# A change to a kernel

A Trainium2 kernel in raw Bass for eight cores. Each change is traced through the code before it is run; then its result is given, and at the end why.

## The inputs

From the reference program:

~~~python
kernel_name = 'mk_recurrent_d1_jaxref_1024_739be9'
~~~

The reference program's inputs, by name, type and shape, before any split over the cores:

~~~text
L0_attn_x: float32 [16, 4096, 1024]
L0_attn_time_decay: float32 [1024]
L0_attn_time_first: float32 [1024]
L0_attn_time_mix_k: float32 [1, 1, 1024]
L0_attn_time_mix_v: float32 [1, 1, 1024]
L0_attn_time_mix_r: float32 [1, 1, 1024]
L0_attn_Wk: float32 [1024, 1024]
L0_attn_Wv: float32 [1024, 1024]
L0_attn_Wr: float32 [1024, 1024]
L0_attn_Wo: float32 [1024, 1024]
L0_ffn_W_fc: float32 [4096, 1024]
L0_ffn_b_fc: float32 [4096]
L0_ffn_A_fc: float32 [16, 1024]
L0_ffn_B_fc: float32 [4096, 16]
L0_ffn_W_proj: float32 [1024, 4096]
L0_ffn_b_proj: float32 [1024]
L0_ffn_A_proj: float32 [16, 4096]
L0_ffn_B_proj: float32 [1024, 16]
~~~

## The kernel

This version passes the check below. Parts that the changes do not touch are left out, as marked.

~~~python
import numpy as np
import ml_dtypes
import concourse.bass as bass
import concourse.mybir as mybir
from concourse.bass_utils import run_bass_kernel_spmd
from contextlib import ExitStack
F32 = mybir.dt.float32
BF16 = mybir.dt.bfloat16
AF = mybir.ActivationFunctionType
ALU = mybir.AluOpType
AX = mybir.AxisListType
BF = ml_dtypes.bfloat16
C = 1024
CB = 8
FF = 4096
FB = 32
R = 16
TC = 512
NCH = 16
NCORE = 8
ROWS = 2 * 4096
XW = TC + 2
NSLAB = 56
RING = 8
MAGIC = 12582912.0
CAP = float(2 ** 40)
A_LEN = 50
def use_mid(i):
    return A_LEN * i + (8 if i == 0 else 0)
def use_r(i, db):
    return A_LEN * i + db + (0 if i == 0 else 1)
def use_fc(i, fb):
    return A_LEN * i + 9 + fb
def use_mid2(i):
    return A_LEN * i + 41
def use_pj(i, g):
    return A_LEN * i + 42 + g
def slab_r(i, db):
    return NSLAB * i + db
def slab_fc(i, fb):
    return NSLAB * i + 8 + 6 * (fb // 4) + fb % 4 + (2 if i == 0 else 0)
def slab_k(i, db):
    return NSLAB * i + 8 + 6 * db + (0 if i == 0 else 4)
def slab_v(i, db):
    return slab_k(i, db) + 1
def is_cast(n):
    if n < NSLAB:
        return n < 8 or (n - 8) % 6 < 2
    return n < NSLAB + 8 or (n < 2 * NSLAB and (n - NSLAB - 8) % 6 >= 4)
def is_rounded(n):
    return n < NSLAB and not is_cast(n)
def is_kept(n):
    return is_rounded(n) or (n >= NSLAB and is_cast(n))
def landed(n):
    return 16 * sum(1 for m in range(n % RING, n + 1, RING)
                    if is_cast(m) == is_cast(n) and not is_rounded(m))
def kept(n):
    return 16 * sum(1 for m in range(n % RING, n, RING) if is_kept(m))
FC_REST = [fb for fb in range(FB) if fb % 4]
FC_AT = [24 + fb // 4 if fb % 4 == 0 else FC_REST.index(fb) for fb in range(FB)]
PJ_AT = [16, 17, 18, 19] + list(range(16)) + list(range(20, 32))
def build_nc():
    nc = bass.Bass("TRN2", target_bir_lowering=False,
                   dynamic_dma_scratch_size=2048)
    def din(name, shape, dt=F32):
        return nc.dram_tensor(name, shape, dt, kind="ExternalInput").ap()
    xd = din("xd", [ROWS, C])
    xt = din("xt", [NCH * C, TC])
    y = nc.dram_tensor("y", [ROWS, C], F32, kind="ExternalOutput").ap()
# ... lines 70 to 78 left out
    def scratch(name, shape):
        return nc.dram_tensor(name, shape, BF16, kind="Internal").ap()
    tok = nc.dram_tensor("tok", [4, TC], F32, kind="Internal").ap()
    wk_s = scratch("wk_s", [C, C]); wv_s = scratch("wv_s", [C, C])
    wr_s = scratch("wr_s", [C, C]); wfc_s = scratch("wfc_s", [FF, C])
    with ExitStack() as ctx:
        def sb(name, shape, dt=F32):
            return ctx.enter_context(nc.sbuf_tensor(name, shape, dt))
# ... lines 87 to 90 left out
        with nc.sbuf_tensor("first", [128, 2048], F32) as staged:
# ... lines 92 to 106 left out
        s_eyef = sb("s_eyef", [128, 128])
# ... lines 108 to 112 left out
        vw = sb("vw", [128, 8])
        pm = sb("pm", [128, 24])
        am = sb("am", [128, 2])
        scl = sb("scl", [128, 8])
        cst = sb("cst", [128, 2])
        st = sb("st", [128, 48])
        mv = sb("mv", [128, 8])
        rs = sb("rs", [128, 4])
        car = sb("car", [128, 24])
        bt = sb("bt", [128, 8])
        bh = sb("bh", [128, 24], BF16)
        with nc.sbuf_tensor("stg", [128, 32 * 1024], F32) as staged:
            stg = staged
        xld = sb("xld", [128, 2048])
        xnn = sb("xnn", [128, 4096], BF16)
        wo = sb("wo", [128, CB * 1024], BF16)
        wpj = sb("wpj", [128, FB * 1024], BF16)
        h = sb("h", [128, FB * 512], BF16)
        xres, gt = xg[:, 0:1536], xg[:, 1536:2560]
        terms_f = xr[:, :].bitcast(F32)
        e1, ab, ee = terms_f[:, 0:512], terms_f[:, 512:1536], terms_f[:, 1536:2048]
        xraw = xnn[:, :].bitcast(F32)
        def place(n, count=1):
            return stg[:, n * 1024:(n + count) * 1024]
        transit = xg[:, 0:2048]
# ... lines 138 to 140 left out
                    xv[:, :].bitcast(F32), terms_f, transit])
        PA = ctx.enter_context(nc.psum_tensor("PA", [128, 2048], F32))
        PK = ctx.enter_context(nc.psum_tensor("PK", [128, 1024], F32))
        PV = ctx.enter_context(nc.psum_tensor("PV", [128, 1024], F32))
        def sem(name):
            return ctx.enter_context(nc.semaphore("sem_" + name))
        pe_small = sem("pe_small"); pe_T = sem("pe_T")
        pe_mid = sem("pe_mid"); pe_w = sem("pe_w"); pe_fc = sem("pe_fc")
        pe_mid2 = sem("pe_mid2"); pe_pj = sem("pe_pj"); pe_o = sem("pe_o")
        a_A = sem("a_A"); a_T = sem("a_T"); a_ew = sem("a_ew"); a_q = sem("a_q"); a_fq = sem("a_fq")
        a_lv = sem("a_lv"); a_rs = sem("a_rs")
        a_a = sem("a_a"); a_b = sem("a_b"); a_e = sem("a_e")
        a_ln = sem("a_ln"); a_rd = sem("a_rd")
        v_const = sem("v_const"); v_vw = sem("v_vw")
        v_pm = sem("v_pm"); v_pmx = sem("v_pmx"); v_am = sem("v_am"); v_sc = sem("v_sc")
# ... lines 156 to 170 left out
        q_xt = [sem(f"q_xt{s}") for s in range(4)]
# ... lines 172 to 178 left out
        N_SMALL = 5
        ALONE = (3, 7, 11, 15)
        MOVED = {41: 1, 42: -1}
        def bank_a(n):
            if n >= A_LEN:
                n += MOVED.get(n % A_LEN, 0)
            return PA[:, (n % 4) * 512:(n % 4 + 1) * 512]
        def bank_k(db):
            return PK[:, (db % 2) * 512:(db % 2 + 1) * 512]
        def bank_v(db):
            return PV[:, (db % 2) * 512:(db % 2 + 1) * 512]
        def bank_t(tb):
            return bank_k(tb).bitcast(BF16)
        def slot(n):
            return ring[:, (n % RING) * 1024:(n % RING + 1) * 1024]
        tmk, tmv, tmr = vec[:, 16:24], vec[:, 24:32], vec[:, 32:40]
        xn3 = xn_ct[:, :].rearrange("p (cb t) -> p cb t", t=XW)
        ext3 = ext[:, :].rearrange("p (a t) -> p a t", t=513)
        car3 = car[:, :].rearrange("p (db a) -> p db a", a=3)
        mv3 = mv[:, :].rearrange("p (t two) -> p t two", two=2)
        oe, qe, pe_ = ext[:, 0:513], ext[:, 513:1026], ext[:, 1026:1539]
        with nc.Block() as block:
            @block.tensor
            def _(e):
                def open_a(n):
                    if n >= A_LEN and n % A_LEN in (41, 42, 45):
                        e.wait_ge(a_A, n - 3 + {41: 1, 42: -1, 45: 1}[n % A_LEN])
                    elif n >= 4:
                        e.wait_ge(a_A, n - 3)
                    return bank_a(n)
                def slab(n):
                    if is_rounded(n):
                        e.wait_ge(v_fq, 4 * ((n - 8) // 6) + (n - 8) % 6 - 1)
                    else:
                        e.wait_ge((q_cs if is_cast(n) else q_sl)[n % RING], landed(n))
                    return slot(n)
                def turn(c, tb):
                    e.wait_ge(v_xn, 4 * c + tb + 1)
                    if tb >= 2:
                        e.wait_ge(a_T, 4 * c + tb - 1)
                    elif c > 0:
                        e.wait_ge(v_e1, 8 * (c - 1) + 7 + tb)
                    for cb in range(CB):
                        t = e.transpose(bank_t(tb)[:, cb * 128:(cb + 1) * 128],
                                        xnn[:, tb * 1024 + cb * 128:
                                            tb * 1024 + (cb + 1) * 128], s_eyeb[:, :])
                    t.then_inc(pe_T, 1)
                def product(dst, w, rhs, width, off, done):
                    for cb in range(CB):
                        o = cb * width + off
                        t = e.matmul(dst, w[:, cb * 128:(cb + 1) * 128],
                                     rhs[:, o:o + 512], start=(cb == 0), stop=(cb == 7))
                    t.then_inc(done, 1)
                def middle(i):
                    p = open_a(use_mid(i))
                    for cb in range(CB):
                        if i == 1 and cb == 0:
                            e.wait_ge(a_T, 8)
                        if i > 1:
                            e.wait_ge(v_xt, 8 * (i - 2) + cb + 1)
                        o = cb * XW + 2
                        t = e.matmul(p, afc[:, cb * 128:(cb + 1) * 128],
                                     xn_ct[:, o:o + 512], start=(cb == 0), stop=(cb == 7))
                    t.then_inc(pe_mid, 1)
                def receive(i):
                    e.wait_ge(v_mr, 8 * (i + 1))
                    for db in range(8):
                        p = open_a(use_r(i, db))
                        product(p, slab(slab_r(i, db)), xr, 512, 0, pe_w)
                def key_value(i, db):
                    if db == 0:
                        e.wait_ge(v_mv, 8 * (i + 1))
                    if i == 0 and db == 1:
                        e.wait_ge(v_scale, 1)
                    if db >= 2 or i > 0:
                        e.wait_ge(v_e1, 8 * i + db - 1)
                    product(bank_k(db), slab(slab_k(i, db)), xk, 512, 0, pe_w)
                    if db >= 2:
                        e.wait_ge(v_bv, 8 * i + db - 1)
                    elif i > 0:
                        e.wait_ge(v_sg, 8 * (i - 1) + 7 + db)
                    product(bank_v(db), slab(slab_v(i, db)), xv, 512, 0, pe_w)
                def expand(i, db):
                    for fb in range(4 * db, 4 * db + 4):
                        p = open_a(use_fc(i, fb))
                        w = slab(slab_fc(i, fb))
                        for cb in range(CB):
                            o = cb * XW + 2
                            t = e.matmul(p, w[:, cb * 128:(cb + 1) * 128],
                                         xn_ct[:, o:o + 512], start=(cb == 0), stop=False)
                        t.then_inc(pe_w, 1)
                    if db == 0:
                        e.wait_ge(a_A, use_mid(i) + 1)
                    for j in range(4):
                        t = e.matmul(bank_a(use_fc(i, 4 * db + j)),
                                     bfc[32 * j:32 * j + 32, db * 128:(db + 1) * 128],
                                     mid[32 * j:32 * j + 32, :], start=False, stop=True,
                                     tile_position=(32 * j, 0))
                    t.then_inc(pe_fc, 1)
                def project(i, g):
                    tb, half = g // 2, g % 2
                    p = open_a(use_pj(i, g))
                    for fb in range(FB):
                        if g == 0 and fb >= 28:
                            e.wait_ge(a_A, use_fc(i, fb) + 1)
                        o = fb * 1024 + half * 512
                        e.matmul(p, h[:, fb * 512 + tb * 128:fb * 512 + (tb + 1) * 128],
                                 wpj[:, o:o + 512], start=(fb == 0), stop=False)
                def project_end(i, g):
# ... lines 288 to 292 left out
                    e.matmul(bank_a(use_pj(i, g)), mid2[:, tb * 128:(tb + 1) * 128],
                             bpj[:, half * 512:(half + 1) * 512],
                             start=False, stop=True).then_inc(pe_pj, 1)
                def project_first():
                    for g in range(3):
# ... lines 298 to 305 left out
                                     h[:, fb * 512 + tb * 128:fb * 512 + (tb + 1) * 128],
                                     wpj[:, o:o + 512], start=(fb == 0), stop=False)
                def magnitude(m):
                    if m == 1:
                        e.wait_ge(v_e1, 8)
                        e.wait_ge(v_bv, 8)
                    e.wait_ge(v_pmx, m + 1)
                    e.transpose(PK[0:1, 512:640], am[:, 0:1], s_eyef[:, :]
                                ).then_inc(pe_small, 1)
                    e.wait_ge(v_am, m + 1)
                    e.matmul(PV[:, 512:513], s_ones[:, :], am[0:1, 1:2],
                             start=True, stop=True).then_inc(pe_small, 1)
                def middle2(i):
                    p = open_a(use_mid2(i))
                    if i == 0:
                        e.wait_ge(a_A, use_fc(i, FB - 1) + 1)
                    for fb in range(FB):
                        j = fb % 4
                        t = e.matmul(p[32 * j:32 * j + 32, :], apj[:, fb * 32:(fb + 1) * 32],
                                     h[:, fb * 512:(fb + 1) * 512],
                                     start=(fb < 4), stop=(fb >= FB - 4),
                                     tile_position=(0, 32 * j))
                    t.then_inc(pe_mid2, 1)
# ... lines 329 to 371 left out
                for i in range(1, NCH):
                    middle(i)
                    receive(i)
                    for db in range(8):
                        expand(i, db)
                        key_value(i, db)
                    project(i, 0)
                    middle2(i)
                    project(i, 1)
                    project_end(i, 0)
                    project_end(i, 1)
                    output(i, 0)
                    output(i, 1)
# ... lines 385 to 389 left out
            def _(e):
                def tokens(c, tb):
                    if c == 0 and tb >= 2:
                        return first[:, (tb - 2) * 1024:(tb - 1) * 1024]
                    return xld[:, tb % 2 * 1024:(tb % 2 + 1) * 1024]
                def stats(c, tb):
                    m = 4 * c + tb
                    s = tb % 2
                    e.wait_ge(q_x[s], 16 * (m // 2 + 1))
                    if c > 0:
                        e.wait_ge(v_ag, m - 3)
                    for half in range(2):
                        e.bn_stats(st[:, tb * 12 + half * 6:tb * 12 + half * 6 + 6],
                                   tokens(c, tb)[:, half * 512:half * 512 + 512]
                                   ).then_inc(v_st, 1)
                    if c > 0:
                        if c <= 2:
                            e.wait_ge(v_xn, m - 3)
                        else:
                            e.wait_ge(q_tok, 32 * (c - 2))
                        e.wait_ge(a_lv, 2 * c - 2 + tb // 2 + 1)
                    e.wait_ge(v_st, 2 * m + 2)
                    e.bn_aggr(mv[:, 2 * tb:2 * tb + 2], st[:, tb * 12:tb * 12 + 12]
                              ).then_inc(v_ag, 1)
                def normalise(c, tb):
                    m = 4 * c + tb
                    e.wait_ge(a_rs, 2 * c + tb // 2 + 1)
                    e.wait_ge(v_ag, m + 1)
                    if c == 1:
                        e.wait_ge(v_fq, 6)
# ... lines 420 to 423 left out
                def previous(c):
                    if c % 8 == 0:
                        e.memset(xn3[:, :, 1:2], 0.0).then_inc(v_pv, 1)
                    else:
                        e.wait_ge(v_mv, 8 * c)
                        e.tensor_copy(xn3[:, :, 1:2], xn3[:, :, 513:514]
                                      ).then_inc(v_pv, 1)
                def spread(c, cb):
                    k = 8 * (c - 2) + cb
                    raw = xraw[:, cb % 4 * 512:(cb % 4 + 1) * 512]
                    e.wait_ge(q_xt[cb % 4], 16 * (2 * (c - 2) + cb // 4 + 1))
                    if cb == 0:
                        e.wait_ge(q_mb, 32 * (c - 1))
                        e.wait_ge(pe_fc, 8 * c)
                        e.wait_ge(v_pv, c + 1)
                    e.tensor_tensor(raw, raw, mb[:, :], ALU.subtract).then_inc(v_xs, 1)
                    e.wait_ge(v_xs, k + 1)
                    e.tensor_tensor(xn_ct[:, cb * XW + 2:cb * XW + 514], raw, rb[:, :],
                                    ALU.mult).then_inc(v_xt, 1)
                def mix(c, cb):
                    k = 8 * c + cb
                    o = cb * XW
                    now, ago = xn_ct[:, o + 2:o + 514], xn_ct[:, o + 1:o + 513]
                    d = num if cb % 2 == 0 else den
                    if c > 1:
                        e.wait_ge(v_xt, 8 * (c - 2) + cb + 1)
                    elif cb == 0:
                        e.wait_ge(a_T, 4 * (c + 1))
                    if cb == 0:
                        e.wait_ge(v_pv, c + 1)
                        if c > 0:
                            e.wait_ge(v_rw, 8 * c)
                        if c == 1:
                            e.wait_ge(v_qd, 16)
                    if k >= 2:
                        e.wait_ge(v_mv, k - 1)
                    e.tensor_tensor(d[:, :], now, ago, ALU.subtract).then_inc(v_d, 1)
                    e.wait_ge(v_d, k + 1)
                    e.scalar_tensor_tensor(xr[:, cb * 512:(cb + 1) * 512], d[:, :],
                                           tmr[:, cb:cb + 1], ago, ALU.mult, ALU.add
                                           ).then_inc(v_mr, 1)
                    e.scalar_tensor_tensor(xk[:, cb * 512:(cb + 1) * 512], d[:, :],
                                           tmk[:, cb:cb + 1], ago, ALU.mult, ALU.add
                                           ).then_inc(v_mk, 1)
                    e.scalar_tensor_tensor(xv[:, cb * 512:(cb + 1) * 512], d[:, :],
                                           tmv[:, cb:cb + 1], ago, ALU.mult, ALU.add
                                           ).then_inc(v_mv, 1)
                def wkv_front(i, db):
                    k = 8 * i + db
                    if k > 0:
                        e.wait_ge(v_num, k)
                        e.wait_ge(v_co, k)
                    if db == 0:
                        e.wait_ge(v_car, i // 8 + 1)
                    e.tensor_copy(ext3[:, :, 0:1], car3[:, db:db + 1, :].rearrange(
                        "p one a -> p a one")).then_inc(v_ci, 1)
                    e.wait_ge(v_ci, k + 1)
                    e.wait_ge(pe_w, slab_k(i, db) + 1)
                    if i % 8 == 0:
                        e.tensor_scalar(oe[:, 0:1], bank_k(db)[:, 0:1],
                                        vec[:, 8 + db:9 + db], None, ALU.add
                                        ).then_inc(v_o0, 1)
                        e.wait_ge(v_o0, 8 * (i // 8) + db + 1)
                    e.tensor_tensor_scan(oe[:, 1:513], vw[:, db:db + 1].broadcast_to([128, 512]),
                                         bank_k(db), oe[:, 0:1], ALU.add, ALU.max
                                         ).then_inc(v_o, 1)
                    e.wait_ge(v_o, k + 1)
                    e.tensor_tensor(e1[:, :], bank_k(db), oe[:, 0:512], ALU.subtract
                                    ).then_inc(v_e1, 1)
                def wkv_back(i, db):
                    k = 8 * i + db
                    e.wait_ge(a_b, k + 1)
                    e.tensor_scalar(ab[:, :], ab[:, :], 1.0, None, ALU.min
                                    ).then_inc(v_ab, 1)
                    e.wait_ge(v_ab, k + 1)
                    e.tensor_tensor_scan(qe[:, 1:513], ab[:, 0:512], ab[:, 512:1024],
                                         qe[:, 0:1], ALU.mult, ALU.add).then_inc(v_q, 1)
                    e.wait_ge(a_e, k + 1)
                    e.wait_ge(pe_w, slab_v(i, db) + 1)
                    if db > 0:
                        e.wait_ge(v_rw, k)
                    e.scalar_tensor_tensor(num[:, :], ee[:, :], CAP, bank_v(db),
                                           ALU.min, ALU.mult).then_inc(v_n1, 1)
                    e.wait_ge(v_q, k + 1)
                    e.scalar_tensor_tensor(den[:, :], ee[:, :], CAP, qe[:, 0:512],
                                           ALU.min, ALU.add).then_inc(v_den, 1)
                    e.tensor_tensor(ab[:, 512:1024], ab[:, 512:1024], bank_v(db), ALU.mult
                                    ).then_inc(v_bv, 1)
                    e.wait_ge(v_bv, k + 1)
                    e.tensor_tensor_scan(pe_[:, 1:513], ab[:, 0:512], ab[:, 512:1024],
                                         pe_[:, 0:1], ALU.mult, ALU.add).then_inc(v_p, 1)
                    e.wait_ge(v_p, k + 1)
                    e.tensor_copy(car3[:, db:db + 1, :].rearrange("p one a -> p a one"),
                                  ext3[:, :, 512:513]).then_inc(v_co, 1)
                    e.wait_ge(v_n1, k + 1)
                    e.tensor_tensor(num[:, :], num[:, :], pe_[:, 0:512], ALU.add
                                    ).then_inc(v_num, 1)
                def wkv_tail(i, db):
                    k = 8 * i + db
                    e.wait_ge(a_rd, k + 1)
                    e.wait_ge(v_num, k + 1)
                    e.tensor_tensor(num[:, :], num[:, :], den[:, :], ALU.mult
                                    ).then_inc(v_t1, 1)
                    e.wait_ge(v_t1, k + 1)
                    e.wait_ge(a_A, use_r(i, db) + 1)
                    e.tensor_tensor(sr[:, db * 512:(db + 1) * 512], num[:, :],
                                    sr[:, db * 512:(db + 1) * 512], ALU.mult
                                    ).then_inc(v_rw, 1)
                def final(i, g):
                    n = 8 * i + g
                    s, gs = n % 3, g % 2
                    gate = gt[:, gs * 512:(gs + 1) * 512]
                    rest = xres[:, s * 512:(s + 1) * 512]
                    e.wait_ge(a_A, use_pj(i, g) + 1)
                    e.wait_ge(pe_o, n + 1)
                    e.tensor_tensor(gate, gate, bank_v(g), ALU.mult).then_inc(v_sg, 1)
                    e.wait_ge(v_sg, n + 1)
                    e.wait_ge(q_xr[s], 16 * (n // 3 + 1))
                    e.tensor_tensor(rest, rest, gate, ALU.add).then_inc(v_y, 1)
# ... lines 543 to 552 left out
                def largest(s, at, count):
                    e.tensor_reduce(pm[:, s:s + 1], place(at, count), AX.X, ALU.max,
                                    apply_absolute_value=True).then_inc(v_pm, 1)
                def largest_fc(s):
                    e.wait_ge(q_stg[s], 16)
                    largest(s, 4 * s, 4)
                def largest_proj(s):
                    e.wait_ge(q_pj[s - 1], 16)
                    if s == 1:
                        largest(13 + s, 4, 2)
                    else:
                        largest(13 + s, 3 * s, 3)
                def largest_transit(t):
                    e.wait_ge(q_tr, 16 * (t + 1))
                    e.tensor_reduce(pm[:, 8 + t:9 + t], transit, AX.X, ALU.max,
                                    apply_absolute_value=True).then_inc(v_tr, 1)
                def scale(m):
                    if m == 0:
                        e.wait_ge(v_pm, 8)
                        e.tensor_reduce(am[:, 0:1], pm[:, 0:8], AX.X, ALU.max
                                        ).then_inc(v_pmx, 1)
                    else:
                        e.wait_ge(v_pm, 15)
                        e.wait_ge(v_tr, 6)
                        e.wait_ge(pe_small, 2)
                        e.tensor_reduce(am[:, 0:1], pm[:, 8:21], AX.X, ALU.max
                                        ).then_inc(v_pmx, 1)
                    e.wait_ge(pe_small, 2 * m + 1)
                    e.tensor_reduce(am[0:1, 1:2], PK[0:1, 512:640], AX.X, ALU.max
                                    ).then_inc(v_am, 1)
                    e.wait_ge(pe_small, 2 * m + 2)
                    e.tensor_scalar(scl[:, 3 * m:3 * m + 1], PV[:, 512:513], 1.0 / 127.0,
                                    None, ALU.mult).then_inc(v_scale, 1)
                    e.wait_ge(v_scale, m + 1)
                    e.reciprocal(scl[:, 3 * m + 1:3 * m + 2], scl[:, 3 * m:3 * m + 1]
                                 ).then_inc(v_inv, 1)
                    e.wait_ge(v_inv, m + 1)
                    e.tensor_scalar(scl[:, 3 * m + 2:3 * m + 3],
                                    scl[:, 3 * m + 1:3 * m + 2], 2.0, None, ALU.mult
                                    ).then_inc(v_sc, 1)
                def round_fc(fb):
                    n = slab_fc(0, fb)
                    e.wait_ge(a_fq, fb + 1)
                    e.wait_ge(pe_w, n - RING + 1)
                    if kept(n) > 0:
                        e.wait_ge(q_st[n % RING], kept(n))
                    e.tensor_scalar(slot(n), place(FC_AT[fb]), MAGIC, 127.0,
                                    ALU.subtract, ALU.min).then_inc(v_fq, 1)
# ... lines 601 to 633 left out
                for s in range(8):
# ... lines 635 to 645 left out
                    if s == 6:
                        normalise(1, 2)
                        normalise(1, 3)
                    if s < 7:
                        for fb in range(4 * s + 4, 4 * s + 8):
                            round_fc(fb)
                    if s < 6:
                        largest_transit(s)
                    if s >= 2:
                        largest_proj(s - 1)
                    if s == 1:
                        stats(1, 0)
                        stats(1, 1)
                    if s == 4:
                        stats(1, 2)
                        stats(1, 3)
                wkv_tail(0, 7)
                largest_proj(7)
                scale(1)
                split_bias()
                for j in range(16):
                    round_proj(j)
                for g in range(8):
# ... lines 669 to 672 left out
                for i in range(1, NCH):
                    ahead = i + 1 < NCH
                    if i % 8 == 0:
                        e.wait_ge(v_co, 8 * i)
                        e.memset(car[:, :], 0.0).then_inc(v_car, 1)
                    if ahead:
                        stats(i + 1, 0)
                        stats(i + 1, 1)
                    for db in range(8):
                        wkv_front(i, db)
                        if db > 0:
                            wkv_tail(i, db - 1)
                        wkv_back(i, db)
                        if ahead and db == 1:
                            previous(i + 1)
                            stats(i + 1, 2)
                            stats(i + 1, 3)
                    wkv_tail(i, 7)
                    for g in range(8):
                        if ahead and g == 0:
                            for cb in range(4):
                                spread(i + 1, cb)
                                mix(i + 1, cb)
                        final(i, g)
                        if ahead and g in (1, 2):
                            for cb in (2 * g + 2, 2 * g + 3):
                                spread(i + 1, cb)
                                mix(i + 1, cb)
            @block.scalar
            def _(e):
                def deviation(c, pair):
                    lo = 2 * pair
                    e.wait_ge(v_ag, 4 * c + lo + 2)
                    if 0 < c <= 2:
                        e.wait_ge(v_xn, 4 * (c - 1) + lo + 2)
                    elif c > 2:
                        e.wait_ge(q_tok, 32 * (c - 2))
                    e.activation(out=rs[:, lo:lo + 2],
                                 in_=mv3[:, lo:lo + 2, 1:2].rearrange("p t one -> p (t one)"),
                                 func=AF.Ln, bias=cst[:, 0:1]).then_inc(a_lv, 1)
                    e.wait_ge(a_lv, 2 * c + pair + 1)
                    e.activation(out=rs[:, lo:lo + 2], in_=rs[:, lo:lo + 2], func=AF.Exp,
                                 scale=-0.5).then_inc(a_rs, 1)
                def turned(c, tb):
                    e.wait_ge(pe_T, 4 * c + tb + 1)
                    if tb == 0 and c > 0:
                        e.wait_ge(pe_fc, 8 * c)
                        e.wait_ge(v_pv, c + 1)
                    e.copy(xn3[:, :, 2 + tb * 128:2 + (tb + 1) * 128],
                           bank_t(tb).rearrange("p (cb t) -> p cb t", t=128)
                           ).then_inc(a_T, 1)
                def inverse(i, db):
                    k = 8 * i + db
                    e.wait_ge(v_den, k + 1)
                    e.activation(out=den[:, :], in_=den[:, :], func=AF.Ln
                                 ).then_inc(a_ln, 1)
                    e.wait_ge(a_ln, k + 1)
                    e.activation(out=den[:, :], in_=den[:, :], func=AF.Exp, scale=-1.0
                                 ).then_inc(a_rd, 1)
                def terms(i, db):
                    k = 8 * i + db
                    e.wait_ge(v_e1, k + 1)
                    e.activation(out=ab[:, 0:512], in_=e1[:, :], func=AF.Exp, scale=-1.0,
                                 bias=vw[:, db:db + 1]).then_inc(a_a, 1)
                    e.activation(out=ab[:, 512:1024], in_=e1[:, :], func=AF.Exp,
                                 bias=ew[:, db:db + 1]).then_inc(a_b, 1)
                    e.activation(out=ee[:, :], in_=e1[:, :], func=AF.Exp,
                                 bias=vec[:, 8 + db:9 + db]).then_inc(a_e, 1)
                def gate(i, g):
                    n = use_pj(i, g)
                    e.wait_ge(pe_pj, 8 * i + g + 1)
                    if 8 * i + g >= 2:
                        e.wait_ge(v_y, 8 * i + g - 1)
                    e.activation(out=gt[:, (g % 2) * 512:(g % 2 + 1) * 512], in_=bank_a(n),
                                 func=AF.Silu, scale=scl[:, 3:4]).then_inc(a_A, 1)
# ... lines 748 to 754 left out
                def sigmoid(i, db):
                    e.wait_ge(pe_w, slab_r(i, db) + 1)
                    if i > 0 and db == 0:
                        e.wait_ge(pe_o, 8 * i)
                    e.activation(out=sr[:, db * 512:(db + 1) * 512],
                                 in_=bank_a(use_r(i, db)), func=AF.Sigmoid
                                 ).then_inc(a_A, 1)
                def middle(i):
                    e.wait_ge(pe_mid, i + 1)
                    if i > 0:
                        e.wait_ge(pe_fc, 8 * i)
                    e.activation(out=mid[:, :], in_=bank_a(use_mid(i)),
                                 func=AF.Copy, scale=scl[:, 2:3]).then_inc(a_A, 1)
                def middle2(i):
                    e.wait_ge(pe_mid2, i + 1)
                    e.activation(out=mid2[:, :], in_=bank_a(use_mid2(i)), func=AF.Identity,
                                 scale=scl[:, 5:6], bias=s_ones3[:, 0:1]).then_inc(a_A, 1)
                def gelu(i, fb):
                    e.wait_ge(pe_fc, 8 * i + fb // 4 + 1)
                    if i > 0 and fb == 0:
                        e.wait_ge(pe_pj, 8 * i)
                    e.activation(out=h[:, fb * 512:(fb + 1) * 512],
                                 in_=bank_a(use_fc(i, fb)), func=AF.Gelu,
                                 scale=scl[:, 0:1], bias=vec[:, 40 + fb:41 + fb]
                                 ).then_inc(a_A, 1)
                def quotient_fc(fb):
                    part = place(FC_AT[fb])
                    e.activation(out=part, in_=part, func=AF.Identity, scale=scl[:, 1:2],
                                 bias=cst[:, 1:2]).then_inc(a_fq, 1)
                def stage_proj(s):
                    e.wait_ge(v_fq, 4 * s + 4)
                    at, count = (4, 2) if s == 1 else (3 * s, 3)
                    n = at - 4
                    e.dma_start(out=place(at, count).rearrange("p (i c) -> p i c", i=count),
                                in_=w_wpj[n * 128:(n + count) * 128, :].rearrange(
                                    "(i p) c -> p i c", p=128)).then_inc(q_pj[s - 1], 16)
                def pass_pair(t):
                    if t > 0:
                        e.wait_ge(v_tr, t)
                    n = 20 + 2 * t
                    e.dma_start(out=transit.rearrange("p (i c) -> p i c", i=2),
                                in_=w_wpj[n * 128:(n + 2) * 128, :].rearrange(
                                    "(i p) c -> p i c", p=128)).then_inc(q_tr, 16)
# ... lines 798 to 805 left out
                for fb in range(4, 8):
                    quotient_fc(fb)
                for db in range(8):
                    if db > 0:
                        inverse(0, db - 1)
                        terms(0, db)
                        stage_proj(db)
                        if db < 6:
                            pass_pair(db)
                    if db == 2 or db == 5:
                        deviation(1, db // 3)
                    for fb in range(4 * db, 4 * db + 4):
                        gelu(0, fb)
                    if db < 6:
                        for fb in range(4 * db + 8, 4 * db + 12):
                            quotient_fc(fb)
                for tb in range(4):
                    turned(1, tb)
                inverse(0, 7)
                e.wait_ge(v_sc, 2)
                e.wait_ge(v_rw, 8)
                for j in range(16):
                    if 10 <= j < 15:
                        e.wait_ge(q_rr[j - 10], 16)
                    if j not in ALONE:
# ... lines 831 to 853 left out
            def _(e):
                def cast_slab(n, src, row):
                    if n >= RING:
                        e.wait_ge(pe_w, n - RING + 1)
                    if kept(n) > 0:
                        e.wait_ge(q_st[n % RING], kept(n))
                    e.dma_start(out=slot(n), in_=src[row * 128:(row + 1) * 128, :]
                                ).then_inc(q_cs[n % RING], 16)
                def fetch_pair(j):
                    n = 2 * j
                    e.dma_start(out=pairs[j].rearrange("p (i c) -> p i c", i=2),
                                in_=w_wpj[n * 128:(n + 2) * 128, :].rearrange(
                                    "(i p) c -> p i c", p=128)).then_inc(q_rr[j - 10], 16)
# ... lines 867 to 876 left out
                for j in range(4):
                    e.dma_start(out=bfc[32 * j:32 * j + R, :],
                                in_=w_bfcB[R * j:R * (j + 1), :]).then_inc(q_a, 16)
                    e.dma_start(out=bpj[32 * j:32 * j + R, :], in_=w_bpjB[:, :]
                                ).then_inc(q_a, 16)
                for db in range(8):
                    cast_slab(slab_k(0, db), w_wk, db)
                    cast_slab(slab_v(0, db), w_wv, db)
                e.wait_ge(pe_w, slab_k(0, 7) + 1)
                fetch_pair(12)
                e.wait_ge(pe_w, slab_v(0, 7) + 1)
                fetch_pair(13)
                for s in range(4):
# ... lines 890 to 911 left out
                for db in range(8):
                    cast_slab(slab_k(1, db), w_wk, db)
                    cast_slab(slab_v(1, db), w_wv, db)
                e.wait_ge(pe_T, 8)
                for c in range(2, NCH):
                    t = tok[c % 2 * 2:c % 2 * 2 + 2, :]
                    e.wait_ge(v_ag, 4 * c + 4)
                    e.wait_ge(a_rs, 2 * c + 2)
                    e.dma_start(out=t[0:1, :].rearrange("one (t p) -> p (one t)", p=128),
                                in_=mv3[:, :, 0:1].rearrange("p t one -> p (t one)"),
                                allow_slow_non_contiguous=True).then_inc(q_tok, 16)
                    e.dma_start(out=t[1:2, :].rearrange("one (t p) -> p (one t)", p=128),
                                in_=rs[:, :], allow_slow_non_contiguous=True
                                ).then_inc(q_tok, 16)
                    e.wait_ge(q_tok, 32 * (c - 1))
                    if c > 2:
                        e.wait_ge(v_xt, 8 * (c - 2))
                    e.dma_start(out=mb[:, :], in_=t[0:1, :].broadcast_to([128, TC])
                                ).then_inc(q_mb, 16)
                    e.dma_start(out=rb[:, :], in_=t[1:2, :].broadcast_to([128, TC])
                                ).then_inc(q_mb, 16)
                    for cb in range(CB):
                        k = 8 * (c - 2) + cb
                        if k >= 4:
                            e.wait_ge(v_xt, k - 3)
                        r0 = c * C + cb * 128
                        e.dma_start(out=xraw[:, cb % 4 * 512:(cb % 4 + 1) * 512],
                                    in_=xt[r0:r0 + 128, :]).then_inc(q_xt[cb % 4], 16)
            @block.sync
            def _(e):
                def fetch_x(c, tb):
                    m = 4 * c + tb
                    s = tb % 2
                    room = xld[:, s * 1024:(s + 1) * 1024]
                    if c == 0 and tb >= 2:
                        room = first[:, s * 1024:(s + 1) * 1024]
                    elif m >= 10:
                        e.wait_ge(v_ag, m - 1)
                    elif m >= 2:
                        e.wait_ge(v_xn, m - 1)
                    if c == 1 and tb < 2:
                        e.wait_ge(v_fq, 3)
                    e.dma_start(out=room,
                                in_=xd[m * 128:(m + 1) * 128, :]).then_inc(q_x[s], 16)
                def fetch_slab(n, src, row):
                    e.wait_ge(pe_w, n - RING + 1)
                    if is_kept(n - RING):
                        e.wait_ge(q_st[n % RING], kept(n))
                    e.dma_start(out=slot(n), in_=src[row * 128:(row + 1) * 128, :]
                                ).then_inc(q_sl[n % RING], 16)
                def fetch_rest(n):
                    s, i, g = n % 3, n // 8, n % 8
                    if n >= 3:
                        e.wait_ge(q_y[s], 16 * (n // 3))
                    r0 = i * TC + (g // 2) * 128
                    e.dma_start(out=xres[:, s * 512:(s + 1) * 512],
                                in_=xd[r0:r0 + 128, (g % 2) * 512:(g % 2 + 1) * 512]
                                ).then_inc(q_xr[s], 16)
                def store(n):
                    s, i, g = n % 3, n // 8, n % 8
                    r0 = i * TC + (g // 2) * 128
                    e.wait_ge(v_y, n + 1)
                    e.dma_start(out=y[r0:r0 + 128, (g % 2) * 512:(g % 2 + 1) * 512],
                                in_=xres[:, s * 512:(s + 1) * 512]).then_inc(q_y[s], 16)
                def stage_fc(s):
                    e.dma_start(out=place(4 * s, 4).rearrange("p (i c) -> p i c", i=4),
                                in_=w_wfc[s * 512:(s + 1) * 512, :].rearrange(
                                    "(i p) c -> p i c", p=128)).then_inc(q_stg[s], 16)
                def keep_cast(n, dst, row):
                    e.wait_ge(q_cs[n % RING], landed(n))
                    e.dma_start(out=dst[row * 128:(row + 1) * 128, :], in_=slot(n)
                                ).then_inc(q_st[n % RING], 16)
                def keep_fc(fb):
                    n = slab_fc(0, fb)
                    e.wait_ge(v_fq, fb + 1)
                    e.dma_start(out=wfc_s[fb * 128:(fb + 1) * 128, :], in_=slot(n)
                                ).then_inc(q_st[n % RING], 16)
# ... lines 989 to 991 left out
                e.dma_start(out=s_eyeb[:, :], in_=eye_b[:, :]).then_inc(q_small, 16)
                e.dma_start(out=s_eyef[:, :], in_=eye_f[:, :]).then_inc(q_small, 16)
                e.dma_start(out=s_ones[:, :], in_=ones1[:, :]).then_inc(q_small, 16)
                e.dma_start(out=s_ones3[:, :], in_=ones3[:, :]).then_inc(q_small, 16)
                for s in range(1, 8):
                    stage_fc(s)
                e.wait_ge(v_xn, 4)
                e.wait_ge(pe_T, 4)
                stage_fc(0)
                for fb in range(4):
# ... lines 1002 to 1015 left out
                for n in range(3):
                    fetch_rest(n)
                for i in range(NCH):
                    if i == 1:
                        for s in range(RING):
                            e.wait_ge(q_st[s], kept(NSLAB + s))
                        for db in range(8):
                            keep_cast(slab_r(1, db), wr_s, db)
                    if i > 0:
                        for db in range(8):
                            for fb in range(4 * db, 4 * db + 4):
                                fetch_slab(slab_fc(i, fb), wfc_s, fb)
                            if i == 1:
                                if db > 0:
# ... lines 1030 to 1045 left out
                        if i + 1 < NCH:
                            for db in range(8):
                                fetch_slab(slab_r(i + 1, db), wr_s, db)
                    for g in range(8):
                        store(8 * i + g)
                        if 8 * i + g + 3 < 8 * NCH:
                            fetch_rest(8 * i + g + 3)
                for s in range(3):
                    e.wait_ge(q_y[s], 16 * len(range(s, 8 * NCH, 3)))
    return nc
_NC_CACHE = [None]
def kernel(L0_attn_x, L0_attn_time_decay, L0_attn_time_first, L0_attn_time_mix_k,
           L0_attn_time_mix_v, L0_attn_time_mix_r, L0_attn_Wk, L0_attn_Wv,
           L0_attn_Wr, L0_attn_Wo, L0_ffn_W_fc, L0_ffn_b_fc, L0_ffn_A_fc,
# ... lines 1060 to 1063 left out
    def cols(a):
        return f32(a).reshape(-1, 128).T
    def slabs(w):
        n = w.shape[0] // 128
        return np.ascontiguousarray(
            f32(w).reshape(n, 128, 8, 128).transpose(0, 3, 2, 1).reshape(n * 128, 1024))
    def blocks(w, order):
        return np.ascontiguousarray(w.reshape(-1, 128, C)[order].reshape(-1, C))
    def taps(a, width, at):
        n = a.shape[1] // 128
        t = f32(a).reshape(R, n, 128).transpose(2, 1, 0)
        out = np.zeros((128, n, width), dtype=np.float32)
        for c in at:
            out[:, :, c:c + R] = t
        return out.reshape(128, n * width)
# ... lines 1079 to 1116 left out
~~~

## The check

Each version is built for the chip and then run in the instruction-level simulator with its race detector on. The run must end, and the outputs must be finite and agree with the reference within bounds. A version can fail by a data race, a semaphore race, a deadlock, NaN or inf, wrong values, a read of memory that it has not written, or a refusal by the build. The simulator fills memory that was never written with NaN and refuses most reads of bytes that still belong to an earlier tile.

## Change 1, to the kernel above

~~~diff
--- before.py
+++ after.py
@@ -116,8 +116,8 @@
         scl = sb("scl", [128, 8])
         cst = sb("cst", [128, 2])
         st = sb("st", [128, 48])
-        mv = sb("mv", [128, 8])
-        rs = sb("rs", [128, 4])
+        mvr = sb("mvr", [128, 12])
+        mt = sb("mt", [12, 128])
         car = sb("car", [128, 24])
         bt = sb("bt", [128, 8])
         bh = sb("bh", [128, 24], BF16)
@@ -128,6 +128,7 @@
         wo = sb("wo", [128, CB * 1024], BF16)
         wpj = sb("wpj", [128, FB * 1024], BF16)
         h = sb("h", [128, FB * 512], BF16)
+        mv, rs = mvr[:, 0:8], mvr[:, 8:12]
         xres, gt = xg[:, 0:1536], xg[:, 1536:2560]
         terms_f = xr[:, :].bitcast(F32)
         e1, ab, ee = terms_f[:, 0:512], terms_f[:, 512:1536], terms_f[:, 1536:2048]
@@ -144,7 +145,7 @@
         PV = ctx.enter_context(nc.psum_tensor("PV", [128, 1024], F32))
         def sem(name):
             return ctx.enter_context(nc.semaphore("sem_" + name))
-        pe_small = sem("pe_small"); pe_T = sem("pe_T")
+        pe_small = sem("pe_small"); pe_ms = sem("pe_ms"); v_mt = sem("v_mt"); pe_T = sem("pe_T")
         pe_mid = sem("pe_mid"); pe_w = sem("pe_w"); pe_fc = sem("pe_fc")
         pe_mid2 = sem("pe_mid2"); pe_pj = sem("pe_pj"); pe_o = sem("pe_o")
         a_A = sem("a_A"); a_T = sem("a_T"); a_ew = sem("a_ew"); a_q = sem("a_q"); a_fq = sem("a_fq")
@@ -195,7 +196,7 @@
         xn3 = xn_ct[:, :].rearrange("p (cb t) -> p cb t", t=XW)
         ext3 = ext[:, :].rearrange("p (a t) -> p a t", t=513)
         car3 = car[:, :].rearrange("p (db a) -> p db a", a=3)
-        mv3 = mv[:, :].rearrange("p (t two) -> p t two", two=2)
+        mv3 = mv.rearrange("p (t two) -> p t two", two=2)
         oe, qe, pe_ = ext[:, 0:513], ext[:, 513:1026], ext[:, 1026:1539]
         with nc.Block() as block:
             @block.tensor
@@ -250,6 +251,8 @@
                         e.wait_ge(v_mv, 8 * (i + 1))
                     if i == 0 and db == 1:
                         e.wait_ge(v_scale, 1)
+                    if i >= 2 and db == 0:
+                        e.wait_ge(v_mt, i - 1)
                     if db >= 2 or i > 0:
                         e.wait_ge(v_e1, 8 * i + db - 1)
                     product(bank_k(db), slab(slab_k(i, db)), xk, 512, 0, pe_w)
@@ -309,6 +312,7 @@
                     if m == 1:
                         e.wait_ge(v_e1, 8)
                         e.wait_ge(v_bv, 8)
+                        e.wait_ge(a_T, 8)
                     e.wait_ge(v_pmx, m + 1)
                     e.transpose(PK[0:1, 512:640], am[:, 0:1], s_eyef[:, :]
                                 ).then_inc(pe_small, 1)
@@ -375,6 +379,12 @@
                     for db in range(8):
                         expand(i, db)
                         key_value(i, db)
+                    if i + 1 < NCH:
+                        e.wait_ge(v_ag, 4 * i + 8)
+                        e.wait_ge(a_rs, 2 * i + 4)
+                        e.wait_ge(v_e1, 8 * i + 7)
+                        e.transpose(PK[0:12, 0:128], mvr[:, :], s_eyef[:, :]
+                                    ).then_inc(pe_ms, 1)
                     project(i, 0)
                     middle2(i)
                     project(i, 1)
@@ -406,7 +416,7 @@
                         if c <= 2:
                             e.wait_ge(v_xn, m - 3)
                         else:
-                            e.wait_ge(q_tok, 32 * (c - 2))
+                            e.wait_ge(pe_ms, c - 2)
                         e.wait_ge(a_lv, 2 * c - 2 + tb // 2 + 1)
                     e.wait_ge(v_st, 2 * m + 2)
                     e.bn_aggr(mv[:, 2 * tb:2 * tb + 2], st[:, tb * 12:tb * 12 + 12]
@@ -649,8 +659,6 @@
                     if s < 7:
                         for fb in range(4 * s + 4, 4 * s + 8):
                             round_fc(fb)
-                    if s < 6:
-                        largest_transit(s)
                     if s >= 2:
                         largest_proj(s - 1)
                     if s == 1:
@@ -659,6 +667,8 @@
                     if s == 4:
                         stats(1, 2)
                         stats(1, 3)
+                    if s < 6:
+                        largest_transit(s)
                 wkv_tail(0, 7)
                 largest_proj(7)
                 scale(1)
@@ -682,6 +692,11 @@
                         wkv_front(i, db)
                         if db > 0:
                             wkv_tail(i, db - 1)
+                        if ahead and db == 7:
+                            e.wait_ge(pe_ms, i)
+                            if i > 1:
+                                e.wait_ge(q_tok, 80 * (i - 1))
+                            e.tensor_copy(mt[:, :], PK[0:12, 0:128]).then_inc(v_mt, 1)
                         wkv_back(i, db)
                         if ahead and db == 1:
                             previous(i + 1)
@@ -690,14 +705,13 @@
                     wkv_tail(i, 7)
                     for g in range(8):
                         if ahead and g == 0:
-                            for cb in range(4):
+                            for cb in range(2):
                                 spread(i + 1, cb)
                                 mix(i + 1, cb)
                         final(i, g)
-                        if ahead and g in (1, 2):
-                            for cb in (2 * g + 2, 2 * g + 3):
-                                spread(i + 1, cb)
-                                mix(i + 1, cb)
+                        if ahead and 1 <= g <= 6:
+                            spread(i + 1, g + 1)
+                            mix(i + 1, g + 1)
             @block.scalar
             def _(e):
                 def deviation(c, pair):
@@ -706,7 +720,7 @@
                     if 0 < c <= 2:
                         e.wait_ge(v_xn, 4 * (c - 1) + lo + 2)
                     elif c > 2:
-                        e.wait_ge(q_tok, 32 * (c - 2))
+                        e.wait_ge(pe_ms, c - 2)
                     e.activation(out=rs[:, lo:lo + 2],
                                  in_=mv3[:, lo:lo + 2, 1:2].rearrange("p t one -> p (t one)"),
                                  func=AF.Ln, bias=cst[:, 0:1]).then_inc(a_lv, 1)
@@ -809,19 +823,19 @@
                     if db > 0:
                         inverse(0, db - 1)
                         terms(0, db)
-                        stage_proj(db)
                         if db < 6:
                             pass_pair(db)
+                        stage_proj(db)
                     if db == 2 or db == 5:
                         deviation(1, db // 3)
-                    for fb in range(4 * db, 4 * db + 4):
-                        gelu(0, fb)
                     if db < 6:
                         for fb in range(4 * db + 8, 4 * db + 12):
                             quotient_fc(fb)
+                    for fb in range(4 * db, 4 * db + 4):
+                        gelu(0, fb)
+                inverse(0, 7)
                 for tb in range(4):
                     turned(1, tb)
-                inverse(0, 7)
                 e.wait_ge(v_sc, 2)
                 e.wait_ge(v_rw, 8)
                 for j in range(16):
@@ -880,6 +894,8 @@
                     e.dma_start(out=bpj[32 * j:32 * j + R, :], in_=w_bpjB[:, :]
                                 ).then_inc(q_a, 16)
                 for db in range(8):
+                    if db == 1:
+                        e.wait_ge(v_pm, 8)
                     cast_slab(slab_k(0, db), w_wk, db)
                     cast_slab(slab_v(0, db), w_wv, db)
                 e.wait_ge(pe_w, slab_k(0, 7) + 1)
@@ -915,28 +931,30 @@
                 e.wait_ge(pe_T, 8)
                 for c in range(2, NCH):
                     t = tok[c % 2 * 2:c % 2 * 2 + 2, :]
-                    e.wait_ge(v_ag, 4 * c + 4)
-                    e.wait_ge(a_rs, 2 * c + 2)
-                    e.dma_start(out=t[0:1, :].rearrange("one (t p) -> p (one t)", p=128),
-                                in_=mv3[:, :, 0:1].rearrange("p t one -> p (t one)"),
-                                allow_slow_non_contiguous=True).then_inc(q_tok, 16)
-                    e.dma_start(out=t[1:2, :].rearrange("one (t p) -> p (one t)", p=128),
-                                in_=rs[:, :], allow_slow_non_contiguous=True
-                                ).then_inc(q_tok, 16)
-                    e.wait_ge(q_tok, 32 * (c - 1))
+                    def raw(cb):
+                        k = 8 * (c - 2) + cb
+                        if k >= 4:
+                            e.wait_ge(v_xt, k - 3)
+                        r0 = c * C + cb * 128
+                        e.dma_start(out=xraw[:, cb % 4 * 512:(cb % 4 + 1) * 512],
+                                    in_=xt[r0:r0 + 128, :]).then_inc(q_xt[cb % 4], 16)
+                    for cb in range(4):
+                        raw(cb)
+                    e.wait_ge(v_mt, c - 1)
+                    for n in range(4):
+                        e.dma_start(out=t[0:1, n * 128:(n + 1) * 128], in_=mt[2 * n:2 * n + 1, :]
+                                    ).then_inc(q_tok, 16)
+                    e.dma_start(out=t[1:2, :].rearrange("one (t p) -> (one t) p", p=128),
+                                in_=mt[8:12, :]).then_inc(q_tok, 16)
+                    e.wait_ge(q_tok, 80 * (c - 1))
                     if c > 2:
                         e.wait_ge(v_xt, 8 * (c - 2))
                     e.dma_start(out=mb[:, :], in_=t[0:1, :].broadcast_to([128, TC])
                                 ).then_inc(q_mb, 16)
                     e.dma_start(out=rb[:, :], in_=t[1:2, :].broadcast_to([128, TC])
                                 ).then_inc(q_mb, 16)
-                    for cb in range(CB):
-                        k = 8 * (c - 2) + cb
-                        if k >= 4:
-                            e.wait_ge(v_xt, k - 3)
-                        r0 = c * C + cb * 128
-                        e.dma_start(out=xraw[:, cb % 4 * 512:(cb % 4 + 1) * 512],
-                                    in_=xt[r0:r0 + 128, :]).then_inc(q_xt[cb % 4], 16)
+                    for cb in range(4, CB):
+                        raw(cb)
             @block.sync
             def _(e):
                 def fetch_x(c, tb):
@@ -1019,8 +1037,6 @@
                     if i == 1:
                         for s in range(RING):
                             e.wait_ge(q_st[s], kept(NSLAB + s))
-                        for db in range(8):
-                            keep_cast(slab_r(1, db), wr_s, db)
                     if i > 0:
                         for db in range(8):
                             for fb in range(4 * db, 4 * db + 4):
@@ -1050,6 +1066,9 @@
                         store(8 * i + g)
                         if 8 * i + g + 3 < 8 * NCH:
                             fetch_rest(8 * i + g + 3)
+                        if i == 0 and g >= 4:
+                            for db in (2 * g - 8, 2 * g - 7):
+                                keep_cast(slab_r(1, db), wr_s, db)
                 for s in range(3):
                     e.wait_ge(q_y[s], 16 * len(range(s, 8 * NCH, 3)))
     return nc
~~~

### Trace

1. Hunks in order.
   - `mv`/`rs` become views of `mvr [128,12]`; `mt [12,128]` is new; `mv3` comes from a view.
   - New semaphores `pe_ms`, `v_mt`.
   - PE: `key_value` gains a `v_mt` wait, `magnitude(1)` gains `a_T >= 8`, and each i>=1 with a successor gains a transpose `mvr -> PK[0:12,0:128]`.
   - Vector: `bn_aggr` waits `pe_ms`; `largest_transit` moves to the end of the s body; `PK -> mt` is copied at db 7; `spread`/`mix` are spaced out over g.
   - Scalar: `deviation` waits `pe_ms`; `pass_pair`/`stage_proj`, quotient/gelu and `inverse(0,7)`/`turned` swap.
   - gpsimd: `v_pm >= 8` before db 1; raw loads 0..3 come before the statistics; five token DMAs per c.
   - Sync: `keep_cast` of `slab_r(1,db)` moves into i=0, g>=4.

2. Operands. The transpose takes fp32 `[128,12]` with `s_eyef` and writes `[12,128]` at partition 0, the form of the existing `am[:, 0:1]` transpose. It writes 512 bytes of one bank. VectorE may read PSUM, and `mt` is in SBUF. `mv[:, 2*tb:2*tb+2]` slices a view as `gt[:, ...]` already does. `mvr` is the same 48 bytes as before; `mt` adds 512 bytes per partition. The total cannot be formed because allocation lines are left out.

3. Layout. `mv3` puts the mean of block t in column 2t, and `rs` sits in columns 8..11. After the transpose, row 2n is mean n and row 8+n is rs n. `t[0:1, n*128:(n+1)*128]` takes `mt[2*n:2*n+1, :]`, and `t[1:2, :]`, viewed as `[4,128]`, takes `mt[8:12, :]`. This gives the old token order.

4. Are the transpose's inputs complete? For i=1 PE waits `v_ag >= 12` and `a_rs >= 6`. `stats(2,3)` makes `v_ag` 12 and `deviation(2,1)` makes `a_rs` 6. For i=14 they are 64 and 32, from c=15. Could c=i+2 overwrite early? At c=3 both `bn_aggr` and `deviation` wait `pe_ms >= 1`, the transpose of c=2; at c=15 they wait 13. At c=2 the retained `v_xn` waits cover normalisation of c=1. All twelve columns are written before the first read.

5. PSUM bank 0 of PK. Its last user is key db=6, whose scan and subtraction precede `v_e1 = 8*i+7`, and PE waits for exactly that. Vector may then be reading db=7, but that is bank 1. The copy follows `e.wait_ge(pe_ms, i)`. The next writer, `key_value(i+1,0)`, waits `v_mt >= i`: 1 at i+1=2, and 14 at 15, the final count. Does project collide? `project` and `middle2` write PA and `final` reads PV, so bank 0 is untouched. The Trainium skill's PSUM page forbids concurrent engine access by bank and quadrant; these waits separate the accesses.

6. Does PE block Vector? At i=1, Vector runs `wkv_front(1,7)` and `wkv_tail(1,6)`, then waits `pe_ms >= 1`. The transpose follows `key_value(1,7)`, which needs `v_e1 >= 14` and `v_bv >= 14`; both come from db=5. It also needs `v_e1 >= 15`, from db=6. `stats(2,3)` ran after db=1. The remaining need is `a_rs` from `deviation(2,1)`. Its place in the scalar loop for i>=1 is left out, so that edge stays unclosed. Its printed inputs are ready by then: `v_ag` 12 and `v_xn`.

7. `mt` and token counts. Five DMAs give 80 per c. At i=2 Vector waits `q_tok >= 80` before rewriting `mt`; at i=14 it waits 1040, thirteen completed sets. gpsimd waits `80*(c-1)` before the broadcasts, so full increments of all five are needed; the next set cannot start before the next `v_mt`. As the Trainium skill's DMA page warns, queue order would not suffice, and this wait supplies the order. Reusing a `tok` half two steps later is safe: `v_mt` c-1 follows `spread(c-2)`, which waited `q_mb`.

8. Early raw loads. For c=2 the first four no longer wait for `v_ag` 12. Could they overwrite staged `xraw` bytes? The preceding loop casts up to slab 111 and waits `pe_w >= 104`. That means PE is inside iteration 1, past `key_value(1,5)`, which needed `v_e1 >= 12`. Vector has then passed its `round_proj` calls, and `pe_T >= 8` finishes the transposes of `xnn`. For c=3, cb=0, k=8 waits `v_xt >= 5`, the end of the previous use of slot 0. The last c repeats this.

9. Spaced mixing. At g=0 blocks 0,1 run; g=1..6 run blocks 2..7, so all eight appear once. `final(i,7)` comes last. Printed PE code needs the new mix only at the next `middle`/`receive`, after the shown `output` calls. Raw 4 waits `v_xt >= 1` from block 0, so the four slots advance. `num` and `den` are free after `wkv_tail(i,7)`.

10. `largest_transit` moved. Scalar db=2 waits `v_tr >= 2`, produced at the end of Vector s=1. That s=1 body needs `terms(0,1)`, `inverse(0,0)` and quotients through 11, all issued by scalar db=1 or earlier. Its `round_fc(11)` waits for a slab needing PE progress only through early gelu groups. At db=5, `v_tr >= 5` ends s=4, whose stats precede it; `deviation(1,1)` follows with `v_ag >= 8`. `stage_proj(5)` waits `v_fq >= 24`, from s=4. At s=0, `pass_pair(0)` is left out. No cycle appears in printed lines.

11. Quotients before gelu. Each quotient touches its own `place(FC_AT[fb])`. `stage_proj(2)` overwrites places 6..8, holding fb 9,10,11, only after `v_fq >= 12`. The quotients moved ahead touch other places than the ones `h` covers for the gelus they pass, so the swap does not expose a staged slab.

12. `inverse(0,7)` before `turned(1)`. Formerly `a_rd` 8 also implied `a_T` 8 and so protected PK bank 1 against `magnitude(1)`. The change adds `e.wait_ge(a_T, 8)`. Other consumers keep `a_T` 8: `mix(1,0)` and `middle(1)`. Reachable? `inverse(0,7)` needs `v_den` 8, from the back of db 7, which does not need `turned`. The old order already required the transposes before `magnitude(1)`.

13. `v_pm >= 8` stops only casts from slab 14 on. `key_value(0,1)`, the consumer of slab 14, already waits `v_scale >= 1`, which follows `v_pm >= 8`. The maxima therefore cannot need that cast. This closes on `scale(0)`.

14. Earlier `keep_cast`. At g=4, sync has stored n=4 and fetched n=7 before waiting for slab 56's cast, so `final(0,5..7)` already have their inputs. Casts 56..63 need `pe_w` 49..56, all iteration 0. Is the later `q_st >= kept(56+s)` ambiguous with the new increment? Each cast waits that same `kept` before loading its slot, and `keep_cast` waits the cast's completion; older increments are thus in first. `fetch_slab(64)` still waits `kept(64)`, including the store of 56. The gpsimd lines that issue these casts are partly left out.

15. No fault follows from the printed lines. The riskiest access is the PE write into PK bank 0, closed by `e.wait_ge(v_e1, 8 * i + 7)` before it and `e.wait_ge(v_mt, i - 1)` after it. The residual risks are the hidden placement of `deviation` and the 512 extra bytes. The forecast is a pass.

Verdict before the run: it passes the check (chance of passing: 81 in 100).

### Result

The version passed the check. It also gave the right result on a Trainium2 chip.

## Why change 1 passed

A near version failed with a data race:

~~~text
PsumBankConflict: PSUM bank conflict (core 0): PE WRITE(PK) and the earlier Activation READ(PK) both use PSUM bank 5, partitions 0-31, and nothing orders them: the earlier instruction is Activation instruction #143 and engine PE is only synchronized with Activation instructions through #141.
Prior Instruction I-23359 : ACT TensorCopy out=[dt.bfloat16@xn_ct_set+386:[[4112, 128], [514, 8], [1, 128]]] in=[dt.bfloat16@PK_set+1024:[[2048, 128], [1, 1024]]]  update:S[sem_a_T]++1
[cut]
~~~

From that version to this one:

~~~diff
--- before.py
+++ after.py
@@ -313,4 +313,5 @@
                         e.wait_ge(v_e1, 8)
                         e.wait_ge(v_bv, 8)
+                        e.wait_ge(a_T, 8)
                     e.wait_ge(v_pmx, m + 1)
                     e.transpose(PK[0:1, 512:640], am[:, 0:1], s_eyef[:, :]
~~~

The easiest place to break was PK's second bank. `turned(1, 3)` reads `bank_t(3)`, which is `bank_k(3)`, columns 512 to 1023, while `magnitude(1)` writes `PK[0:1, 512:640]` in that same bank. In the kernel before the change, scalar issued the `turned(1, tb)` copies before `inverse(0, 7)`. Of the waits before the transpose in `magnitude(1)`, only `e.wait_ge(v_pmx, m + 1)` implied that those copies were done. Vector signalled that after `wkv_tail(0, 7)`, which waits `a_rd` 8, a count raised by scalar after the copies.

The change puts `inverse(0, 7)` first, so `a_rd` 8 no longer says anything about the copies. `e.wait_ge(a_T, 8)` in `magnitude` restores the order: four copies of chunk 0 and four of chunk 1.

The near version differs only by lacking that line. Its message names a PE write of PK against an Activation `TensorCopy` that reads `PK_set+1024` as bf16, writes `xn_ct_set+386` (2 + 3*128, so tb 3) and updates `sem_a_T`. PE was synchronized with Activation only through #141, and the copy is #143. The PE instruction is not named in the printed part, but the added wait stands in `magnitude` before the `am` transpose, whose output `PK[0:1, 512:640]` lies in that bank and in partitions 0-31, and with that wait the run passes.

The rule is in the message and on the Trainium skill's PSUM page: two engines on one bank and quadrant must be ordered.

The trace in hindsight. The forecast was right, and step 12 decided it: it saw that `a_rd` 8 had implied `a_T` 8 and that the added wait replaces it. Step 15's "The riskiest access is the PE write into PK bank 0" picked the new transpose instead; the near run failed at the other bank, which step 12 had closed.

Step 10 holds where it says "Scalar db=2 waits `v_tr >= 2`, produced at the end of Vector s=1": `pass_pair(2)` waits 2 and s=1 produces it. Its "At s=0, `pass_pair(0)` is left out" rightly marks the first load as unseen. 

Steps 2, 6, 10 and 14 left doubts on hidden lines (space, `deviation`, `pass_pair(0)`, cast issue); the pass settles them for the simulator, and the chip run gave the right result.

To carry over. When a change reorders two blocks on one engine, check which waits elsewhere relied on the later block's semaphore to imply that the earlier block had finished, above all where another engine then writes the PSUM bank that the moved block reads.
